# A change to a kernel

A Trainium2 kernel in Tile for eight cores. Each change is traced through the code before it is run; then its result is given, and at the end why.

## The reference

~~~python
import numpy as np
import jax
import jax.numpy as jnp
def _softmax(x, axis=-1):
    return jax.nn.softmax(x, axis=axis)
def _gelu(x):
    return jax.nn.gelu(x, approximate=True)
def _silu(x):
    return jax.nn.silu(x)
def _sigmoid(x):
    return jax.nn.sigmoid(x)
def _layernorm(x, axis=-1, eps=1e-5):
    m = jnp.mean(x, axis=axis, keepdims=True)
    v = jnp.var(x, axis=axis, keepdims=True)
    return (x - m) / jnp.sqrt(v + eps)
def _scatter_add(tgt, idx, src, axis=0):
    return tgt.at[idx].add(src)
def _segment_sum(src, seg, n):
    return jax.ops.segment_sum(src, seg, n)
kernel_name = 'mk_adj_resnorm_d1_adj_256_13a3ee'
def setup_float32(seed: int = 0):
    np.random.seed(seed)
    _w = jnp.asarray
    def _rec_inputs():
        import jax
        import jax.numpy as jnp
        _gk = jax.random.key(0)
        x = 7.22e-05 + 1 * jax.random.normal(jax.random.fold_in(_gk, 1), (8, 4096, 256), jnp.float32)
        _w = (1.0 + jnp.arange(4096, dtype=jnp.float32)) ** -0.5
        _w = _w / _w.mean()
        _pij = jnp.clip(0.00195312 * _w[:, None] * _w[None, :], 0.0, 1.0)
        _a = jax.random.uniform(jax.random.fold_in(_gk, 2), (4096, 4096)) < _pij
        _a = jnp.logical_or(_a, jnp.swapaxes(_a, -1, -2))
        _a = jnp.logical_or(_a, jnp.eye(4096, dtype=bool))
        _af = _a.astype(jnp.float32)
        _af = _af * jax.random.uniform(jax.random.fold_in(_gk, 3), (4096, 4096), jnp.float32, 0.05, 0.119748)
        adj = _af
        return x, adj
    x, adj = _rec_inputs()
    def _L0_gnn_setup():
        import jax, jax.numpy as jnp
        import numpy as np
        B, N, F_IN, F_OUT = (8, 4096, 256, 256)
        key = jax.random.key(0)
        k1, k2, k3 = jax.random.split(key, 3)
        H = jax.random.normal(k1, (B, N, F_IN), dtype=jnp.float32)
        W = jax.random.normal(k2, (F_IN, F_OUT), dtype=jnp.float32) * (1.0 / np.sqrt(F_IN))
        A = jax.random.normal(k3, (N, N), dtype=jnp.float32) * (1.414 * np.sqrt(2.0 / (N + N)))
        return {'H': H, 'W': W, 'A': A}
    _L0_gnn_all = _L0_gnn_setup()
    _L0_gnn_in = {k: v for k, v in _L0_gnn_all.items() if k in ('W', )}
    del _L0_gnn_all
    return {
        "x": x,
        "adj": adj,
        "L0_gnn_W": _L0_gnn_in["W"],
    }
def reference_float32(x, adj, L0_gnn_W):
    import jax
    import jax.numpy as jnp
    def _L0_gnn_ref(H, W, A):
        import jax, jax.numpy as jnp
        import numpy as np
        B, N, F_IN, F_OUT = (8, 4096, 256, 256)
        HW = jnp.einsum('bnf,fo->bno', H, W)
        A_norm = jax.nn.relu((A + A.T) * 0.5)
        D = jnp.sum(A_norm, axis=1)
        D_safe = jnp.where(D > 0, D, 1.0)
        d_inv_sqrt = jnp.where(D > 0, D_safe ** (-0.5), 0.0)
        DAD = d_inv_sqrt[:, None] * A_norm * d_inv_sqrt[None, :]
        L_norm = jnp.eye(N, dtype=H.dtype) - DAD
        out = jnp.einsum('nm,bmo->bno', L_norm, HW)
        return jax.nn.relu(out)
    x = _layernorm(x + _L0_gnn_ref(x, L0_gnn_W, adj), axis=-1)
    return x
def setup_inputs():
    return {k: jnp.asarray(v).astype(jnp.bfloat16) for k, v in setup_float32(0).items()}
def reference(**inputs):
    out = reference_float32(**{k: v.astype(jnp.float32) for k, v in inputs.items()})
    return jax.tree.map(lambda v: v.astype(jnp.bfloat16), out)
~~~

## The kernel

This version passes the check below.

~~~python
from concourse import bass, mybir
from concourse.libnrt import PhysicalAddress, get_dma_mask_from_physical, logical_to_physical_core_id
from concourse.masks import make_identity
ACT = mybir.ActivationFunctionType
ALU = mybir.AluOpType
F32 = mybir.dt.float32
BF16 = mybir.dt.bfloat16
B, N, F = 8, 4096, 256
P = 128
G = 8
SL = N // G
J = SL // P
BP = B // 2
GROUPS = [list(range(8))]
def input_shard_spec():
    return {"x": (None, ("core_a", "core_b", "hbm"), None)}
def kernel(tc, ins, outs):
    nc = tc.nc
    x, adj, w, out = ins["x"], ins["adj"], ins["L0_gnn_W"], outs[0]
    pid = nc.partition_id()
    PIECES = [(bp, i, (0, 1)) for bp in range(BP) for i in range(J)][:-1]
    PIECES += [(BP - 1, J - 1, (0,)), (BP - 1, J - 1, (1,))]
    land = [nc.dram_tensor(f"land{n}", [G, P, len(bs), F], BF16) for n, (bp, i, bs) in enumerate(PIECES)]
    from contextlib import ExitStack
    with ExitStack() as ctx:
        const = ctx.enter_context(tc.tile_pool(name="const", bufs=1))
        big = ctx.enter_context(tc.tile_pool(name="big", bufs=1))
        ident = const.tile([P, P], BF16, name="ident")
        make_identity(nc, ident[:])
        wt = const.tile([P, 2, F], BF16, name="wt")
        nc.sync.dma_start(out=wt[:], in_=w.rearrange("(c p) o -> p c o", p=P))
        xo = big.tile([P, B, J, F], BF16, name="xo")
        def load_x(bp):
            nc.sync.dma_start(
                out=xo[:, 2 * bp:2 * bp + 2].rearrange("p b j f -> p b (j f)"),
                in_=x[2 * bp:2 * bp + 2].rearrange("b (p j) f -> p b (j f)", j=J),
            )
        load_x(0)
        load_x(1)
        eps = const.tile([P, 1], F32, name="eps")
        nc.vector.memset(eps[:], 1e-5)
        warm = const.tile([P, 1], F32, name="warm")
        nc.scalar.activation(warm[:], eps[:], ACT.Sqrt)
        ones = const.tile([P, J], BF16, name="ones")
        nc.vector.memset(ones[:], 1.0)
        zeros = const.tile([P, P], BF16, name="zeros")
        nc.vector.memset(zeros[:], 0.0)
        S = big.tile([P, G * J, SL], BF16, name="S")
        hown = [big.tile([P, J, 2 * F], BF16, name=f"hown{bp}") for bp in range(BP)]
        H = [big.tile([P, J, G, 2 * F], BF16, name=f"H{bp}") for bp in range(2)]
        work = ctx.enter_context(tc.tile_pool(name="work", bufs=2))
        slab = ctx.enter_context(tc.tile_pool(name="slab", bufs=8))
        dsum = const.tile([P, J], F32, name="dsum")
        dinv = const.tile([P, J], F32, name="dinv")
        dneg = const.tile([P, J], F32, name="dneg")
        def project(bp, pools):
            xtp, pst, psh = pools
            for j2 in range(J // 2):
                pt = pst.tile([P, 2, 2, 2, P], BF16, name="pt")
                for jj in range(2):
                    for b in range(2):
                        for c in range(2):
                            nc.tensor.transpose(
                                pt[:, jj, b, c],
                                xo[:, 2 * bp + b, 2 * j2 + jj, c * P:(c + 1) * P],
                                ident[:])
                xt = xtp.tile([P, 2, 2, 2, P], BF16, name="xt")
                nc.scalar.copy(xt[:], pt[:])
                for jj in range(2):
                    ph = psh.tile([P, 2 * F], F32, name="ph")
                    for b in range(2):
                        for c in range(2):
                            nc.tensor.matmul(
                                ph[:, b * F:(b + 1) * F], lhsT=xt[:, jj, b, c],
                                rhs=wt[:, c], start=c == 0, stop=c == 1)
                    nc.vector.tensor_copy(hown[bp][:, 2 * j2 + jj], ph[:])
        with ExitStack() as st:
            stage = st.enter_context(tc.tile_pool(name="stage", bufs=7))
            xtp = st.enter_context(tc.tile_pool(name="xtp", bufs=2))
            pst = st.enter_context(tc.tile_pool(name="pst", bufs=2, space=bass.MemoryType.PSUM))
            psh = st.enter_context(tc.tile_pool(name="psh", bufs=2, space=bass.MemoryType.PSUM))
            psa = st.enter_context(tc.tile_pool(name="psa", bufs=3, space=bass.MemoryType.PSUM))
            psd = st.enter_context(tc.tile_pool(name="psd", bufs=1, space=bass.MemoryType.PSUM))
            pools = (xtp, pst, psh)
            arow = adj[bass.ds(pid * SL, SL), :].rearrange("(p i) (g m) -> g p i m", i=J, g=G)
            acol = adj[:, bass.ds(pid * SL, SL)].rearrange("(g p j) n -> g p j n", g=G, j=J)
            ars, acs = [], []
            for g in range(G):
                ar = stage.tile([P, J, SL], BF16, name="ar")
                ac = stage.tile([P, J, SL], BF16, name="ac")
                nc.sync.dma_start(out=ac[:], in_=acol[g])
                nc.sync.dma_start(out=ar[:], in_=arow[g])
                ars.append(ar)
                acs.append(ac)
            load_x(2)
            load_x(3)
            dps = psd.tile([P, J], F32, name="dps")
            nc.tensor.matmul(dps[:], lhsT=zeros[:], rhs=ones[:], start=True, stop=False)
            def degree(k):
                for i in range(J):
                    nc.tensor.matmul(dps[:, i:i + 1], lhsT=S[:, k, i * P:(i + 1) * P], rhs=ones[:, 0:1],
                                     start=False, stop=k == G * J - 1 and i == J - 1)
            LAG = 3
            project(0, pools)
            project(1, pools)
            for g in range(G):
                for j in range(J):
                    pa = psa.tile([P, SL], F32, name="pa")
                    nc.tensor.matmul(pa[:], lhsT=ident[:],
                                     rhs=acs[g][:, j].rearrange("m (p i) -> m i p", i=J),
                                     start=True, stop=False)
                    for i in range(J):
                        nc.tensor.matmul(
                            pa[:, i * P:(i + 1) * P],
                            lhsT=ars[g][:, i].rearrange("n (p j) -> n j p", j=J)[:, j],
                            rhs=ident[:], start=False, stop=i == J - 1)
                    k = g * J + j
                    if j % 2 == 0:
                        nc.scalar.activation(S[:, k], pa[:], ACT.Relu)
                    else:
                        nc.vector.tensor_scalar(S[:, k], pa[:], 0.0, None, op0=ALU.max)
                    if k >= LAG:
                        degree(k - LAG)
            for k in range(G * J - LAG, G * J):
                degree(k)
            nc.vector.tensor_copy(dsum[:], dps[:])
            nc.vector.scalar_tensor_tensor(dsum[:], dsum[:], 0.0, dsum[:], op0=ALU.is_le, op1=ALU.add)
            nc.vector.reciprocal(dsum[:], dsum[:])
            nc.scalar.activation(dinv[:], dsum[:], ACT.Sqrt)
            nc.vector.tensor_scalar(dneg[:], dinv[:], -1.0, None, op0=ALU.mult)
            def gather(bps):
                with tc.collective(replica_groups=GROUPS, shared_outs=[H[bp][:] for bp in bps],
                                   sems=len(bps) * J) as cc:
                    incs = []
                    for q, bp in enumerate(bps):
                        for j in range(J):
                            hs = slab.tile([P, 2 * F], BF16, name="o")
                            nc.vector.tensor_scalar(hs[:], hown[bp][:, j], dinv[:, j:j + 1], None,
                                                    op0=ALU.mult)
                            incs.append(cc.remote_dma_broadcast_einops(
                                H[bp][:, j], hs[:], remote_sem=cc.sems[q * J + j],
                                repeat="R p f -> S p R f"))
                    for q, bp in enumerate(bps):
                        for j in range(J):
                            cc.wait_inc(cc.sems[q * J + j], incs[q * J + j], acquire=[H[bp][:, j]])
            gather((0, 1))
            project(2, pools)
            project(3, pools)
        late = ctx.enter_context(tc.tile_pool(name="late", bufs=1))
        H += [late.tile([P, J, G, 2 * F], BF16, name=f"H{bp}") for bp in (2, 3)]
        small = ctx.enter_context(tc.tile_pool(name="small", bufs=4))
        psm = ctx.enter_context(tc.tile_pool(name="psm", bufs=8, space=bass.MemoryType.PSUM))
        gather((2, 3))
        def accumulate(pm, bp, i, j, bs):
            for g in range(G):
                nc.tensor.matmul(pm[:], lhsT=S[:, g * J + j, i * P:(i + 1) * P],
                                 rhs=H[bp][:, j, g, bs[0] * F:(bs[-1] + 1) * F], start=j == 0 and g == 0,
                                 stop=j == J - 1 and g == G - 1)
        def finish(pm, bp, i, o, bs):
            nb = len(bs)
            y = work.tile([P, 2, F], F32, name="y")
            lo, hi = bs[0] * F, (bs[-1] + 1) * F
            nc.vector.scalar_tensor_tensor(
                y[:, :nb].rearrange("p b f -> p (b f)"), pm[:], dneg[:, i:i + 1], hown[bp][:, i, lo:hi],
                op0=ALU.mult, op1=ALU.add)
            nc.vector.scalar_tensor_tensor(
                y[:, :nb], y[:, :nb], 0.0, xo[:, 2 * bp + bs[0]:2 * bp + bs[-1] + 1, i],
                op0=ALU.max, op1=ALU.add)
            st = small.tile([P, 2, 6], F32, name="st")
            mv = small.tile([P, 2, 2], F32, name="mv")
            rs = small.tile([P, 2], F32, name="rs")
            for b in range(nb):
                nc.vector.bn_stats(st[:, b], y[:, b])
                nc.vector.bn_aggr(mv[:, b], st[:, b])
            nc.scalar.activation(rs[:, :nb], mv[:, :nb, 1], ACT.Sqrt, bias=eps[:])
            nc.vector.reciprocal(rs[:, :nb], rs[:, :nb])
            for b in range(nb):
                nc.vector.tensor_scalar(o[:, b], y[:, b], mv[:, b, 0:1], rs[:, b:b + 1],
                                        op0=ALU.subtract, op1=ALU.mult)
        with tc.collective(replica_groups=GROUPS, shared_outs=[t[:] for t in land], sems=len(PIECES), stream="out") as cc:
            pms = {i: psm.tile([P, 2 * F], F32, name="pm") for i in range(J)}
            for j in range(J):
                for i in range(J):
                    accumulate(pms[i], 0, i, j, (0, 1))
            for n, (bp, i, bs) in enumerate(PIECES):
                nb = len(bs)
                if bp:
                    pm = psm.tile([P, nb * F], F32, name="pm")
                    for j in range(J):
                        accumulate(pm, bp, i, j, bs)
                else:
                    pm = pms[i]
                o = slab.tile([P, nb, F], BF16, name="o")
                finish(pm, bp, i, o, bs)
                slots = land[n]
                sem = cc.sems[n]
                for arm in tc.SwitchCoreId([mybir.EngineType.Pool], n=256):
                    rank = arm.logical % 8
                    if rank == 0:
                        cc.wait_entry_barrier(synchronizes=[slots[:]])
                        total = 0
                        for r in range(1, 8):
                            src = logical_to_physical_core_id(arm.logical + r, arm.node_id_4, trn_type="TRN2")
                            total += bin(get_dma_mask_from_physical(src, arm.pa.phys)).count("1")
                        cc.wait_inc(sem, total, acquire=[slots[:]])
                    else:
                        dst = logical_to_physical_core_id(arm.logical - rank, arm.node_id_4, trn_type="TRN2")
                        pa = PhysicalAddress.from_phys(dst)
                        cc.remote_dma(
                            slots[rank].rearrange("p b f -> p (b f)"), o[:].rearrange("p b f -> p (b f)"),
                            remote_sem=sem, pid=pa.pnc, routing_id=pa.rid,
                            dma_engine_mask=get_dma_mask_from_physical(arm.pa.phys, dst))
                dst = out[2 * bp + bs[0]:2 * bp + bs[-1] + 1].rearrange("b (q i) f -> q b i f", i=J)[:, :, i]
                nc.sync.dma_start(out=dst[:P], in_=o[:], cond=pid == 0)
                nc.sync.dma_start(out=dst[P:], in_=slots[1:G].rearrange("r p b f -> (r p) b f"), cond=pid == 0)
~~~

## The check

Each version is built for the chip and then run in the instruction-level simulator with its race detector on. The run must end, and the outputs must be finite and agree with the reference within bounds. A version can fail by a data race, a semaphore race, a deadlock, NaN or inf, wrong values, a read of memory that it has not written, or a refusal by the build. The simulator fills memory that was never written with NaN and refuses most reads of bytes that still belong to an earlier tile. Tile gives a tile its slot at its first write; tiles of one tag take their slots in the order in which the code first writes them, while other ready work may be reordered; a deadlock over slots is found when the kernel is built.

## Change 1, to the kernel above

~~~diff
--- before.py
+++ after.py
@@ -18,9 +18,6 @@
     nc = tc.nc
     x, adj, w, out = ins["x"], ins["adj"], ins["L0_gnn_W"], outs[0]
     pid = nc.partition_id()
-    PIECES = [(bp, i, (0, 1)) for bp in range(BP) for i in range(J)][:-1]
-    PIECES += [(BP - 1, J - 1, (0,)), (BP - 1, J - 1, (1,))]
-    land = [nc.dram_tensor(f"land{n}", [G, P, len(bs), F], BF16) for n, (bp, i, bs) in enumerate(PIECES)]
     from contextlib import ExitStack
     with ExitStack() as ctx:
         const = ctx.enter_context(tc.tile_pool(name="const", bufs=1))
@@ -47,9 +44,21 @@
         nc.vector.memset(zeros[:], 0.0)
         S = big.tile([P, G * J, SL], BF16, name="S")
         hown = [big.tile([P, J, 2 * F], BF16, name=f"hown{bp}") for bp in range(BP)]
-        H = [big.tile([P, J, G, 2 * F], BF16, name=f"H{bp}") for bp in range(2)]
+        blk = [big.tile([P, 2, G, 2 * F], BF16, name=f"blk{n}") for n in range(4)]
+        S1 = big.tile([P, G, 2, 2 * P], BF16, name="S1")
+        S2 = big.tile([P, G, 2, 2 * P], BF16, name="S2")
+        S4 = big.tile([P, G, 2, 2 * P], BF16, name="S4")
+        Sv = S[:].rearrange("p (g j) n -> p g j n", g=G)
+        A11, A12 = Sv[:, :, 0:2, 0:2 * P], Sv[:, :, 2:4, 0:2 * P]
+        A21, A22 = Sv[:, :, 0:2, 2 * P:4 * P], Sv[:, :, 2:4, 2 * P:4 * P]
+        def row_combos(g):
+            nc.vector.tensor_tensor(out=S1[:, g], in0=A21[:, g], in1=A22[:, g], op=ALU.add)
+            nc.vector.tensor_tensor(out=S2[:, g], in0=S1[:, g], in1=A11[:, g], op=ALU.subtract)
+            nc.vector.tensor_tensor(out=S4[:, g], in0=A12[:, g], in1=S2[:, g], op=ALU.subtract)
+            nc.vector.tensor_tensor(out=A21[:, g], in0=A11[:, g], in1=A21[:, g], op=ALU.subtract)
         work = ctx.enter_context(tc.tile_pool(name="work", bufs=2))
-        slab = ctx.enter_context(tc.tile_pool(name="slab", bufs=8))
+        hsp = ctx.enter_context(tc.tile_pool(name="hsp", bufs=4))
+        slab = ctx.enter_context(tc.tile_pool(name="slab", bufs=6))
         dsum = const.tile([P, J], F32, name="dsum")
         dinv = const.tile([P, J], F32, name="dinv")
         dneg = const.tile([P, J], F32, name="dneg")
@@ -75,7 +84,7 @@
                                 rhs=wt[:, c], start=c == 0, stop=c == 1)
                     nc.vector.tensor_copy(hown[bp][:, 2 * j2 + jj], ph[:])
         with ExitStack() as st:
-            stage = st.enter_context(tc.tile_pool(name="stage", bufs=7))
+            stage = st.enter_context(tc.tile_pool(name="stage", bufs=4))
             xtp = st.enter_context(tc.tile_pool(name="xtp", bufs=2))
             pst = st.enter_context(tc.tile_pool(name="pst", bufs=2, space=bass.MemoryType.PSUM))
             psh = st.enter_context(tc.tile_pool(name="psh", bufs=2, space=bass.MemoryType.PSUM))
@@ -121,6 +130,8 @@
                         nc.vector.tensor_scalar(S[:, k], pa[:], 0.0, None, op0=ALU.max)
                     if k >= LAG:
                         degree(k - LAG)
+                if g:
+                    row_combos(g - 1)
             for k in range(G * J - LAG, G * J):
                 degree(k)
             nc.vector.tensor_copy(dsum[:], dps[:])
@@ -128,88 +139,145 @@
             nc.vector.reciprocal(dsum[:], dsum[:])
             nc.scalar.activation(dinv[:], dsum[:], ACT.Sqrt)
             nc.vector.tensor_scalar(dneg[:], dinv[:], -1.0, None, op0=ALU.mult)
-            def gather(bps):
-                with tc.collective(replica_groups=GROUPS, shared_outs=[H[bp][:] for bp in bps],
-                                   sems=len(bps) * J) as cc:
+            def gather(quads):
+                with tc.collective(replica_groups=GROUPS, shared_outs=[t[:] for _, _, t in quads],
+                                   sems=2 * len(quads)) as cc:
                     incs = []
-                    for q, bp in enumerate(bps):
-                        for j in range(J):
-                            hs = slab.tile([P, 2 * F], BF16, name="o")
+                    for q, (bp, half, t) in enumerate(quads):
+                        for jj in range(2):
+                            j = 2 * half + jj
+                            hs = hsp.tile([P, 2 * F], BF16, name="hs")
                             nc.vector.tensor_scalar(hs[:], hown[bp][:, j], dinv[:, j:j + 1], None,
                                                     op0=ALU.mult)
                             incs.append(cc.remote_dma_broadcast_einops(
-                                H[bp][:, j], hs[:], remote_sem=cc.sems[q * J + j],
+                                t[:, jj], hs[:], remote_sem=cc.sems[2 * q + jj],
                                 repeat="R p f -> S p R f"))
-                    for q, bp in enumerate(bps):
-                        for j in range(J):
-                            cc.wait_inc(cc.sems[q * J + j], incs[q * J + j], acquire=[H[bp][:, j]])
-            gather((0, 1))
+                    for q, (bp, half, t) in enumerate(quads):
+                        for jj in range(2):
+                            cc.wait_inc(cc.sems[2 * q + jj], incs[2 * q + jj], acquire=[t[:, jj]])
+            gather([(0, 0, blk[0]), (0, 1, blk[1]), (1, 0, blk[2]), (1, 1, blk[3])])
+            row_combos(G - 1)
             project(2, pools)
             project(3, pools)
         late = ctx.enter_context(tc.tile_pool(name="late", bufs=1))
-        H += [late.tile([P, J, G, 2 * F], BF16, name=f"H{bp}") for bp in (2, 3)]
         small = ctx.enter_context(tc.tile_pool(name="small", bufs=4))
         psm = ctx.enter_context(tc.tile_pool(name="psm", bufs=8, space=bass.MemoryType.PSUM))
-        gather((2, 3))
-        def accumulate(pm, bp, i, j, bs):
-            for g in range(G):
-                nc.tensor.matmul(pm[:], lhsT=S[:, g * J + j, i * P:(i + 1) * P],
-                                 rhs=H[bp][:, j, g, bs[0] * F:(bs[-1] + 1) * F], start=j == 0 and g == 0,
-                                 stop=j == J - 1 and g == G - 1)
-        def finish(pm, bp, i, o, bs):
+        X = late.tile([P, 2, G, 2 * F], BF16, name="X")
+        FULL = (0, 2 * F)
+        def product(a, t, by_half=False, parts=((0, FULL), (1, FULL))):
+            tiles = [psm.tile([P, 2 * F], F32, name="pm") for _ in parts]
+            steps = [(n, jj) for n in range(len(parts)) for jj in range(2)]
+            if by_half:
+                steps.sort(key=lambda s: s[1])
+            for n, jj in steps:
+                i, (lo, hi) = parts[n]
+                for g in range(G):
+                    nc.tensor.matmul(
+                        tiles[n][:, lo:hi], lhsT=a[:, g, jj, i * P:(i + 1) * P], rhs=t[:, jj, g, lo:hi],
+                        start=jj == 0 and g == 0, stop=jj == 1 and g == G - 1)
+            return tiles
+        def combine(dst, a, b, op, halves=((0, 0), (0, 1), (1, 0), (1, 1))):
+            for jj, gh in halves:
+                s = slice(gh * G // 2, (gh + 1) * G // 2)
+                nc.vector.tensor_tensor(out=dst[:, jj, s], in0=a[:, jj, s], in1=b[:, jj, s], op=op)
+        def scaled_add(dst, pm, row, add):
+            nc.vector.scalar_tensor_tensor(dst, pm, dneg[:, row:row + 1], add, op0=ALU.mult, op1=ALU.add)
+        def finish(pm, row, add, bp, bs):
             nb = len(bs)
+            c = slice(bs[0] * F, (bs[-1] + 1) * F)
             y = work.tile([P, 2, F], F32, name="y")
-            lo, hi = bs[0] * F, (bs[-1] + 1) * F
+            o = slab.tile([P, nb, F], BF16, name="o")
+            scaled_add(y[:, :nb].rearrange("p b f -> p (b f)"), pm[:, c], row, add[:, c])
             nc.vector.scalar_tensor_tensor(
-                y[:, :nb].rearrange("p b f -> p (b f)"), pm[:], dneg[:, i:i + 1], hown[bp][:, i, lo:hi],
-                op0=ALU.mult, op1=ALU.add)
-            nc.vector.scalar_tensor_tensor(
-                y[:, :nb], y[:, :nb], 0.0, xo[:, 2 * bp + bs[0]:2 * bp + bs[-1] + 1, i],
+                y[:, :nb], y[:, :nb], 0.0, xo[:, 2 * bp + bs[0]:2 * bp + bs[-1] + 1, row],
                 op0=ALU.max, op1=ALU.add)
             st = small.tile([P, 2, 6], F32, name="st")
             mv = small.tile([P, 2, 2], F32, name="mv")
             rs = small.tile([P, 2], F32, name="rs")
+            ms = small.tile([P, 2], F32, name="ms")
             for b in range(nb):
                 nc.vector.bn_stats(st[:, b], y[:, b])
                 nc.vector.bn_aggr(mv[:, b], st[:, b])
             nc.scalar.activation(rs[:, :nb], mv[:, :nb, 1], ACT.Sqrt, bias=eps[:])
             nc.vector.reciprocal(rs[:, :nb], rs[:, :nb])
+            nc.vector.scalar_tensor_tensor(ms[:, :nb], mv[:, :nb, 0], -1.0, rs[:, :nb],
+                                           op0=ALU.mult, op1=ALU.mult)
             for b in range(nb):
-                nc.vector.tensor_scalar(o[:, b], y[:, b], mv[:, b, 0:1], rs[:, b:b + 1],
-                                        op0=ALU.subtract, op1=ALU.mult)
-        with tc.collective(replica_groups=GROUPS, shared_outs=[t[:] for t in land], sems=len(PIECES), stream="out") as cc:
-            pms = {i: psm.tile([P, 2 * F], F32, name="pm") for i in range(J)}
-            for j in range(J):
-                for i in range(J):
-                    accumulate(pms[i], 0, i, j, (0, 1))
-            for n, (bp, i, bs) in enumerate(PIECES):
-                nb = len(bs)
-                if bp:
-                    pm = psm.tile([P, nb * F], F32, name="pm")
-                    for j in range(J):
-                        accumulate(pm, bp, i, j, bs)
-                else:
-                    pm = pms[i]
-                o = slab.tile([P, nb, F], BF16, name="o")
-                finish(pm, bp, i, o, bs)
-                slots = land[n]
-                sem = cc.sems[n]
-                for arm in tc.SwitchCoreId([mybir.EngineType.Pool], n=256):
-                    rank = arm.logical % 8
-                    if rank == 0:
-                        cc.wait_entry_barrier(synchronizes=[slots[:]])
-                        total = 0
-                        for r in range(1, 8):
-                            src = logical_to_physical_core_id(arm.logical + r, arm.node_id_4, trn_type="TRN2")
-                            total += bin(get_dma_mask_from_physical(src, arm.pa.phys)).count("1")
-                        cc.wait_inc(sem, total, acquire=[slots[:]])
-                    else:
-                        dst = logical_to_physical_core_id(arm.logical - rank, arm.node_id_4, trn_type="TRN2")
-                        pa = PhysicalAddress.from_phys(dst)
-                        cc.remote_dma(
-                            slots[rank].rearrange("p b f -> p (b f)"), o[:].rearrange("p b f -> p (b f)"),
-                            remote_sem=sem, pid=pa.pnc, routing_id=pa.rid,
-                            dma_engine_mask=get_dma_mask_from_physical(arm.pa.phys, dst))
-                dst = out[2 * bp + bs[0]:2 * bp + bs[-1] + 1].rearrange("b (q i) f -> q b i f", i=J)[:, :, i]
-                nc.sync.dma_start(out=dst[:P], in_=o[:], cond=pid == 0)
-                nc.sync.dma_start(out=dst[P:], in_=slots[1:G].rearrange("r p b f -> (r p) b f"), cond=pid == 0)
+                nc.scalar.activation(o[:, b], y[:, b], ACT.Identity, bias=ms[:, b:b + 1], scale=rs[:, b:b + 1])
+            return o
+        names = iter(range(100))
+        def emit(pieces):
+            lands = [nc.dram_tensor(f"land{next(names)}", [G, P, len(bs), F], BF16)
+                     for _, _, _, bs, _ in pieces]
+            with tc.collective(replica_groups=GROUPS, shared_outs=[t[:] for t in lands], sems=len(pieces),
+                               stream="out") as cc:
+                for slots, sem, (pm, row, bp, bs, add) in zip(lands, cc.sems, pieces):
+                    o = finish(pm, row, add, bp, bs)
+                    for arm in tc.SwitchCoreId([mybir.EngineType.Pool], n=256):
+                        rank = arm.logical % 8
+                        if rank == 0:
+                            cc.wait_entry_barrier(synchronizes=[slots[:]])
+                            total = 0
+                            for r in range(1, 8):
+                                src = logical_to_physical_core_id(arm.logical + r, arm.node_id_4, trn_type="TRN2")
+                                total += bin(get_dma_mask_from_physical(src, arm.pa.phys)).count("1")
+                            cc.wait_inc(sem, total, acquire=[slots[:]])
+                        else:
+                            dst = logical_to_physical_core_id(arm.logical - rank, arm.node_id_4, trn_type="TRN2")
+                            pa = PhysicalAddress.from_phys(dst)
+                            cc.remote_dma(
+                                slots[rank].rearrange("p b f -> p (b f)"), o[:].rearrange("p b f -> p (b f)"),
+                                remote_sem=sem, pid=pa.pnc, routing_id=pa.rid,
+                                dma_engine_mask=get_dma_mask_from_physical(arm.pa.phys, dst))
+                    dst = out[2 * bp + bs[0]:2 * bp + bs[-1] + 1].rearrange("b (q i) f -> q b i f", i=J)[:, :, row]
+                    nc.sync.dma_start(out=dst[:P], in_=o[:], cond=pid == 0)
+                    nc.sync.dma_start(out=dst[P:], in_=slots[1:G].rearrange("r p b f -> (r p) b f"), cond=pid == 0)
+        both = (0, 1)
+        for u in range(2):
+            L, R = 2 * u, 2 * u + 1
+            B11, B21, B12, B22 = (blk[0], blk[1], blk[2], blk[3]) if u == 0 else (blk[1], blk[3], blk[0], blk[2])
+            Q11 = [late.tile([P, 2 * F], F32, name=f"q11{i}") for i in range(2)]
+            Q12 = [late.tile([P, 2 * F], F32, name=f"q12{i}") for i in range(2)]
+            Q21 = [late.tile([P, 2 * F], F32, name=f"q21{i}") for i in range(2)]
+            Q22 = [late.tile([P, 2 * F], F32, name=f"q22{i}") for i in range(2)]
+            def absorb(pm, i, *qs):
+                for q, row in qs:
+                    scaled_add(q[i][:], pm[i][:], row + i, q[i][:])
+            P1 = product(A11, B11, by_half=u == 0)
+            for i in range(2):
+                scaled_add(Q11[i][:], P1[i][:], i, hown[L][:, i])
+                scaled_add(Q12[i][:], P1[i][:], i, hown[R][:, i])
+                scaled_add(Q21[i][:], P1[i][:], 2 + i, hown[L][:, 2 + i])
+                scaled_add(Q22[i][:], P1[i][:], 2 + i, hown[R][:, 2 + i])
+            combine(X, B12, B11, ALU.subtract)
+            P2 = product(A12, B21)
+            emit([(P2[i], i, L, both, Q11[i]) for i in range(2)])
+            P5 = product(S1, X)
+            T2 = B11
+            for i in range(2):
+                combine(T2, B22, X, ALU.subtract, ((i, 0), (i, 1)))
+                absorb(P5, i, (Q22, 2), (Q12, 0))
+            T3 = B12
+            combine(T3, B22, T3, ALU.subtract)
+            P3 = product(S4, B22)
+            for i in range(2):
+                absorb(P3, i, (Q12, 0))
+            combine(X, B21, T2, ALU.subtract)
+            P6 = product(S2, T2)
+            if u == 0:
+                gather([(2, 0, blk[1]), (2, 1, blk[3])])
+            emit([(P6[i], i, R, both, Q12[i]) for i in range(2)])
+            for i in range(2):
+                absorb(P6, i, (Q22, 2), (Q21, 2))
+            P7 = product(A21, T3)
+            if u == 0:
+                gather([(3, 0, blk[0]), (3, 1, blk[2])])
+            emit([(P7[i], 2 + i, R, both, Q22[i]) for i in range(2)])
+            for i in range(2):
+                absorb(P7, i, (Q21, 2))
+            if u == 0:
+                P4 = product(A22, X)
+                emit([(P4[i], 2 + i, L, both, Q21[i]) for i in range(2)])
+            else:
+                P4 = product(A22, X, parts=((0, FULL), (1, (0, F)), (1, (F, 2 * F))))
+                emit([(P4[0], 2, L, both, Q21[0])] + [(P4[1 + b], 3, L, (b,), Q21[1]) for b in both])
~~~

### Trace

1. The diff, in order.
- `PIECES` and the top-level `land` go; `emit` now creates the DRAM landings.
- `H` becomes four `blk` tiles [P,2,G,512]. `S1`, `S2`, `S4` are new, with views A11..A22 of `S`. `row_combos` overwrites A21.
- Tag `hs` gets its own pool `hsp` (4 slots). `slab` goes from 8 to 6 and `stage` from 7 to 4.
- `row_combos(g-1)` runs inside the g loop, and `row_combos(7)` after the first gather.
- `gather` takes (pair, half, tile) triples with 2 semaphores each.
- The direct product becomes seven products per u, with accumulators `Q11`..`Q22` and temporary `X`.
- `finish` normalises on ScalarE with a new `ms`. `emit` opens one "out" collective per call, eight in all.

2. Space, in bytes per partition. `big`: xo 16384, S 32768, hown 16384, blk 65536, S1/S2/S4 24576, giving 155648. work 4096, hsp 4096, slab 6144 bring it to 169984. The early phase adds stage 2·4·4096 = 32768 and xtp 4096: 206848. Constants padded to 128 B are at most 256+1024+256+6·128 = 2304: 209152. The limit is about 208 KiB, so about 3,700 remain. The late phase adds X 16384, eight Q tiles 16384 and small 4·4·128 = 2048, giving 207104 with constants. Both fit. PSUM is 2+2+3+1 = 8 banks early, then `psm` 8.

3. Is the algebra right? `Sv[:, :, j, n]` holds contraction j and output column n. A11 is contraction half 0 to rows 0..1, A12 contraction half 1 to rows 0..1, A21 and A22 the same for rows 2..3. The first gather puts (0,0), (0,1), (1,0), (1,1) in blk0..3, read as B11, B21, B12, B22. For u=1 they are (2,0) in blk1, (2,1) in blk3, (3,0) in blk0, (3,1) in blk2, matching `blk[1], blk[3], blk[0], blk[2]`.
 S1=A21+A22, S2=S1−A11, S4=A12−S2, and A21 becomes A11−A21. X=B12−B11, T2=B22−X, T3=B22−B12, then X=B21−T2. Outputs: Q11 gets P1+P2. Q12 gets P1+P5+P3+P6. Q22 gets P1+P5+P6+P7. Q21 gets P1+P6+P7+P4, and X has the sign that makes P4 additive. These are Winograd's identities.

4. Is each product scaled for its destination? `scaled_add(Q21[i][:], P1[i][:], 2 + i, ...)` and `absorb` with `row + i` use the destination row's `dneg`. `hown` is added once, at P1, with index i or 2+i. Residual `xo[..., row]` and the output slice `[:, :, row]` agree.

5. In-place A21 against the degree sums. At the end of g=1, `degree(k - LAG)` has reached k=7−3=4, while `row_combos(0)` changes k=0..1 only. At g=7 degree has reached 28 and combos touch g=6 (24..27). The remaining degrees 29..31 precede `row_combos(7)`. Every degree read is earlier in code, so Tile keeps it before the overwrite. Within one call S1 reads A21 before the last line replaces it, and that line's output and input coincide exactly.

6. Overwrites of B tiles. T2 lands in B11 after P1 and the first X have read it. T3 lands in B12, in place, after the first X read it. X is rewritten after P5. The gather to blk1 and blk3 comes after P2, P3, T2, T3 and `combine(X, B21, T2...)`, the last readers of B21 and B22. The gather to blk0 and blk2 comes after P6 (T2) and P7 (T3). Naming the tiles in `shared_outs` is the same mechanism that guards remote writes in each collective, so no remote read/write overlap follows from the printed order. P4 uses A22 and X, neither of them a gather target.

7. Could `hsp` with 4 slots block the 8 sends of gather 1? The fifth `hs` write needs the first send finished. That send needs the entry barrier and no `wait_inc`, since all waits come in a later loop. The old "out" collective reused 8 slots for 17 tiles in the same way, so reuse inside an open collective is workable.

8. PSUM slots: P1, P2, P5, P3 fill eight. P6 takes P1's slots, freed by the eight `scaled_add`s placed before it. P7 takes P2's, freed in `emit`; P4 takes P5's, freed by `absorb`. At u=1 P4 takes three. Each [P,512] fp32 tile fills one bank, so `start` clears no neighbour's bits, interleaving with `by_half` included. In the split product, tile 1 is written in 0:F and tile 2 in F:2F, and `finish` reads just `pm[:, c]` for b=0 and b=1. No unwritten column is read.

9. Q tags have one slot each. u=1's Q11 waits for u=0's `emit` of P2, and Q21 for the `emit` of P4, all earlier code. PE's P1 at u=1 has free banks by then, so no cycle appears. Stage with 4 slots: the `ac` load of g=4 waits for g=0's matmuls, which need only loads 0 and the identity. `project(0)` and `project(1)` use `load_x(0)` and `load_x(1)`, queued before; `load_x(2)` and `load_x(3)` are needed only after the loop.

10. Operands. `scaled_add` has one PSUM input and the rest SBUF. VectorE is limited to one tensor input from PSUM, as the Trainium skill's PSUM page says. Combines are SBUF bf16 from partition 0. ScalarE takes [P,1] fp32 `scale` and `bias`: rs·y − mean·rs equals the old form. `ms` is written after the reciprocal and before use.

11. Pool and collectives. Rank 0 blocks in `cc.wait_inc(sem, total...)` for P2, while gather 2 may be behind it. Peers' P2 needs only gather 1, so their sends arrive. Every core runs the same order, so no cycle forms. Each `emit` has fresh landings and `sems=len(pieces)`; 17 piece semaphores and 16 gather semaphores in total, the same as before. Could a non-root core race into the next "out" collective and have its ready signal counted for the previous barrier? Apart from the entry barrier, non-roots have no wait on one another in an "out" collective, and u=1 has four `emit`s in a row with no gather between. The barrier's bookkeeping is not printed, so no failure can be derived.

12. Accuracy. Rounding S combinations and T to bf16 costs about 2^-9 each. Rows i and 2+i are nodes two apart (`(p i)`), with similar degree, and A is sparse and non-negative. The cancelling terms are therefore a small multiple of the wanted sum, itself scaled by both inverse roots. The estimated error is a few thousandths against a unit-variance bf16 output. The bound is unstated but this is on the scale of the output's own rounding.

13. Weighing: no fault follows from the printed lines. The riskiest new access is the remote refill of blk0..3 during u=0. It is closed by placing `gather([(2, 0, blk[1]), (2, 1, blk[3])])` after the last B21/B22 reader and the second gather after P7. The remaining risk is repeated "out" barriers and accuracy. The version is expected to pass.

Verdict before the run: it passes the check (chance of passing: 71 in 100).

### Result

The version failed with a semaphore race.

~~~text
concourse.bass_interp.WorkerRaceCondition: Worker process crashed during simulation: 1 (exit code 1), 2 (exit code 1), 5 (exit code 1), 7 (exit code 1)
Worker 1 raised bass_rust.SemaphoreRace: core 3 (I-1672) increments semaphore 254:monotonic_254 from 16 to 18 and is ordered neither after Pool (I-940)'s wait for it >= 16 nor after core 0 (I-916) (incremented it to 2), core 3 (I-916) (incremented it to 4), core 5 (I-916) (incremented it to 6), core 2 (I-916) (incremented it to 8), core 7 (I-916) (incremented it to 10), core 1 (I-916) (incremented it to 12), core 4 (I-916) (incremented it to 14), core 6 (I-916) (incremented it to 16), which that wait counted: on hardware it may land first and be what that wait saw instead.
(The other workers' errors are in this exception's `raised`, and on stderr.)
~~~

## Trying a fix

Core 3's I-1672 adds 2 to semaphore 254, unordered against Pool I-940's wait for 16 and against the eight I-916 increments, one per core, that the wait counted. Likely these are entry-barrier signals of two "out" collectives; the numbers' owners are not printed. Before the change one "out" collective held all 17 pieces. Now `emit` opens eight under `stream="out"`, each with fresh `land` tensors, so nothing holds a later ready signal until every peer has passed the earlier barrier. Step 11 raised this and set it aside. In contrast, `gather` refills `blk` tiles whose earlier readers needed every core's data, which orders its signals. A repair must keep one barrier's signals from another's count. Naming the stream per `emit` does so for all eight; one enclosing collective would have to nest the gathers.

~~~diff
--- before.py
+++ after.py
@@ -211,5 +211,5 @@
                      for _, _, _, bs, _ in pieces]
             with tc.collective(replica_groups=GROUPS, shared_outs=[t[:] for t in lands], sems=len(pieces),
-                               stream="out") as cc:
+                               stream=f"out{next(names)}") as cc:
                 for slots, sem, (pm, row, bp, bs, add) in zip(lands, cc.sems, pieces):
                     o = finish(pm, row, add, bp, bs)
~~~

Each `emit` gets a stream name of its own, so a later ready signal should go to a semaphore that no earlier barrier waits on. `next(names)` stays unique, and 8 + 17 numbers fit `range(100)`. The cost is likely seven more barrier semaphores; space in SBUF is unchanged. Open risks are a limit on streams, a barrier that belongs to `gather` after all, and the accuracy of the seven products, which the race hid. Chance of passing: 60 in 100.

The patched version passed the check.

The run confirms that a stream name per `emit` removes the report; it was not run on a chip. That each name brings its own barrier semaphore is a guess at left-out lines, which the pass supports. It cures the fault without added order, at the price of more names. The reason given for "which orders its signals" does not reach the third gather: the earlier readers of `blk[0]` and `blk[2]` needed only the first gather's data. No run reported that place.

## Why change 1 failed

The deciding rule is in the message: a remote increment must be ordered after the wait it could satisfy, or after the increments which that wait counted. Non-root cores only send, to rank 0, and receive nothing in an "out" collective that proves a peer passed its barrier. Before the change the stream was opened once, so no second barrier followed.

On a chip likely only the checker objects: each core sends its next ready signal behind its own barrier wait, so a pass that counts such a signal early still comes after every core has signalled, and every increment still arrives.

The trace in hindsight. Step 11 asked the right question, "Could a non-root core race into the next "out" collective and have its ready signal counted for the previous barrier?", and dropped it with "The barrier's bookkeeping is not printed". The printed code showed enough to rate it a likely failure: `emit` reopens one stream eight times, the passing kernel opened it once over all `PIECES`, and every non-root arm only calls `cc.remote_dma` toward rank 0.

The step also singled out u=1 for lacking gathers. The P7 and P4 `emit`s of u=0 are adjacent too.

"Rank 0 blocks in `cc.wait_inc(sem, total...)`" is false: that call only declares a count and holds no engine; later reads and writes of `slots` wait for it. Step 7's conclusion stands, but its reason, "since all waits come in a later loop", rests on the same mistake. Step 13 then ranked the refill of the `blk` tiles as the riskiest access, above the repeated barriers that failed. Its other remaining risk, accuracy, did not come true: the patched version computes the same seven products and passed. The space sums and the 17 and 16 semaphores recount correctly.

To carry over. When one collective whose cores send only to a root is split into several on the same stream, check what orders each core's next entry signal after every peer's previous barrier wait, or after the signals that the wait counted; fresh destination buffers supply neither order.
